# A change to a kernel

A Trainium2 kernel in Tile. Each change is traced through the code before it is run; then its result is given, and at the end why.

## The inputs

From the reference program:

~~~python
kernel_name = 'mk_hybrid_d2_jaxref_r8_1fa5bc'
~~~

The reference program's inputs, by name, type and shape:

~~~text
L0_attn_a_x: float32 [32, 256, 128]
L0_attn_a_ln_gamma: float32 [128]
L0_attn_a_ln_beta: float32 [128]
L0_attn_a_in_w_f: float32 [512, 128]
L0_attn_a_conv_w_f: float32 [256, 1, 4]
L0_attn_a_conv_b_f: float32 [256]
L0_attn_a_xp_w_f: float32 [40, 256]
L0_attn_a_dtp_w_f: float32 [256, 8]
L0_attn_a_dtp_b_f: float32 [256]
L0_attn_a_A_log_f: float32 [256, 16]
L0_attn_a_D_f: float32 [256]
L0_attn_a_out_w_f: float32 [128, 256]
L0_attn_a_in_w_b: float32 [512, 128]
L0_attn_a_conv_w_b: float32 [256, 1, 4]
L0_attn_a_conv_b_b: float32 [256]
L0_attn_a_xp_w_b: float32 [40, 256]
L0_attn_a_dtp_w_b: float32 [256, 8]
L0_attn_a_dtp_b_b: float32 [256]
L0_attn_a_A_log_b: float32 [256, 16]
L0_attn_a_D_b: float32 [256]
L0_attn_a_out_w_b: float32 [128, 256]
L0_attn_a_proj_w: float32 [128, 256]
L0_attn_a_proj_b: float32 [128]
L0_attn_b_A: float32 [128, 128]
L0_attn_b_B: float32 [128, 128]
L0_attn_b_C: float32 [128, 128]
L0_attn_b_gamma: float32 [128]
L0_attn_b_beta: float32 [128]
L0_ffn_dw_kernel: float32 [128, 1, 3]
L0_ffn_dw_bias: float32 [128]
L0_ffn_pw_w: float32 [128, 128]
L0_ffn_pw_b: float32 [128]
L0_ffn_router_w: float32 [8, 128]
L0_ffn_router_b: float32 [8]
L0_ffn_expert_w: float32 [8, 128, 128]
L0_ffn_expert_b: float32 [8, 128]
L0_ffn_out_w: float32 [128, 128]
L0_ffn_out_b: float32 [128]
L0_ffn_norm_w: float32 [128]
L0_ffn_ff_down_w: float32 [32, 128]
L0_ffn_ff_down_b: float32 [32]
L0_ffn_ff_up_w: float32 [128, 32]
L0_ffn_ff_up_b: float32 [128]
L1_attn_a_qkv_w: float32 [128, 384]
L1_attn_a_qkv_b: float32 [384]
L1_attn_a_rq_w: float32 [128, 32]
L1_attn_a_rq_b: float32 [32]
L1_attn_a_rkv_w: float32 [128, 64]
L1_attn_a_rkv_b: float32 [64]
L1_attn_a_rout_w: float32 [32, 128]
L1_attn_a_rout_b: float32 [128]
L1_attn_a_out_w: float32 [128, 128]
L1_attn_a_out_b: float32 [128]
L1_attn_a_gl_w: float32 [8, 1]
L1_attn_a_gr_w: float32 [8, 1]
L1_attn_b_Wq: float32 [128, 128]
L1_attn_b_Wk: float32 [128, 128]
L1_attn_b_Wv: float32 [128, 128]
L1_attn_b_Wo: float32 [128, 128]
L1_ffn_ln_gamma: float32 [128]
L1_ffn_ln_beta: float32 [128]
L1_ffn_router_w: float32 [128, 8]
L1_ffn_gate_up_w: float32 [8, 128, 1024]
L1_ffn_down_w: float32 [8, 512, 128]
L1_ffn_shared_gate_up_w: float32 [128, 256]
L1_ffn_shared_down_w: float32 [128, 128]
~~~

## The kernel

This version passes the check below. Parts that the changes do not touch are left out, as marked.

~~~python
from contextlib import ExitStack
import ml_dtypes
import numpy as np
import concourse.bacc as bacc
import concourse.bass as bass
import concourse.tile as tile
from concourse import mybir
from concourse._compat import with_exitstack
from concourse.bass_utils import run_bass_kernel_spmd
F32 = mybir.dt.float32
BF16 = mybir.dt.bfloat16
AF = mybir.ActivationFunctionType
ALU = mybir.AluOpType
AX = mybir.AxisListType
PSUM = bass.MemoryType.PSUM
P = 128
B, L = 32, 256
NT = B * L
CH = 512
NCH = NT // CH
DI, DS, DTR, DCONV = 256, 16, 8, 4
E = 8
H, HD = 16, 8
LH, NLAT = 4, 64
FF = 512
NEG = -1.0e30
SCALE = float(1.0 / np.sqrt(HD))
class Packed:
    def __init__(self):
        self.parts, self.at, self.n = [], {}, 0
    def add(self, name, a):
        a = np.asarray(a)
        a = a.reshape(a.shape[0], -1)
        self.parts.append(a)
        self.at[name] = (self.n, a.shape[0], a.shape[1])
        self.n += a.shape[1]
    def array(self, rows):
        out = np.zeros((rows, self.n), np.float32)
        for (start, r, w), a in zip(self.at.values(), self.parts):
            out[:r, start : start + w] = a
        return out
    def view(self, t, name):
        start, r, w = self.at[name]
        return t[0:r, start : start + w]
def halves(v):
    v = np.asarray(v)
    return np.moveaxis(v.reshape(2, P, *v.shape[1:]), 0, 1)
def col(v):
    return np.asarray(v).reshape(-1, 1)
def spaced(w, x):
    w = np.asarray(w)
    out = np.zeros((w.shape[0], 8, 16), np.float32)
    out[:, :, :HD] = w.reshape(w.shape[0], 2, 8, HD)[:, x]
    return out.reshape(w.shape[0], P)
def pack_inputs(i):
    mam, com, att, row, taps = (Packed() for _ in range(5))
# ... lines 57 to 132 left out
def shape_constants():
# ... lines 134 to 139 left out
    c1.add("rev", np.tile(np.arange(E, 0, -1, dtype=np.float32), (P, 4)))
    feat = np.arange(P)
    par = (feat[:, None] // 16) % 2 == np.arange(2)[None]
    c1.add("par", par.astype(np.float32))
    c1.add("ninth", (feat[:, None] % 16 == HD).astype(np.float32))
    for x in range(2):
        pk, dn = np.zeros((2, 8, 16, H, HD), np.float32)
# ... lines 147 to 150 left out
        c1.add(f"den{x}", dn.reshape(P, P))
    c1.add("lheads", (np.arange(32)[:, None] // HD == np.arange(LH)[None]).astype(np.float32))
    rv = np.zeros((P, 2, 32), np.float32)
    for pr in range(2):
# ... lines 155 to 157 left out
    c1.add("rvmask", rv)
    half = HD // 2
    inv = np.float32(10000.0) ** (-np.arange(half, dtype=np.float32) * np.float32(2.0) / np.float32(HD))
    ang = (np.arange(L, dtype=np.float32)[:, None] * inv[None]).astype(np.float32)
    at = (feat % HD) // 2
    used = (feat % 16 < HD)[:, None]
    cos = np.cos(ang)[:, at].T * used
    sin = np.sin(ang)[:, at].T * np.where(feat % 2 == 0, -1.0, 1.0)[:, None] * used
    c1.add("cosq", cos * SCALE)
    c1.add("sinq", sin * SCALE)
    c1.add("cosk", cos)
    c1.add("sink", sin)
    q = np.arange(P)[:, None]
    k = np.arange(L)[None]
    def add_mask(allowed, reps):
        return np.tile(np.where(allowed, 0.0, NEG), (1, reps))
    q1 = q + P
    first = (k < q)[:, :P]
    window = (k < q1) & (k >= q1 - P) & (k >= 1)
    lat = np.arange(NLAT)[None]
    kk, qq = np.arange(P)[:, None], np.arange(L)[None]
    before = np.where(qq < P, kk < qq, (kk >= qq - P) & (kk >= 1))
    masks = np.concatenate(
        [
            np.eye(P),
            add_mask(first, 4),
            add_mask(window, 2),
            add_mask(before, 2),
            add_mask((kk < qq)[:, :P], 4),
            add_mask((k <= q)[:, :P], 4),
            add_mask((kk <= qq)[:, :P], 4),
            add_mask(lat < q // 4, LH),
            add_mask(lat < q1 // 4, LH),
        ],
        axis=1,
    ).astype(ml_dtypes.bfloat16)
    return c, c1, masks
@with_exitstack
def hybrid_kernel(ctx: ExitStack, tc, x_d, out_d, d, packs):
    nc = tc.nc
    mam, com, att, row, tap, cst, cst1 = (packs[k] for k in ("mam", "com", "att", "row", "tap", "cst", "cst1"))
    keep = ctx.enter_context(tc.tile_pool(name="keep", bufs=1))
    xs = [keep.tile([P, CH], F32, name=f"x{c}") for c in range(NCH)]
    cst_t = keep.tile([P, cst.n], F32, name="cst_t")
    com_t = keep.tile([P, com.n], F32, name="com_t")
    row_t = keep.tile([P, row.n], F32, name="row_t")
# ... lines 204 to 208 left out
    def K(name):
        return cst.view(cst_t, name) if name in cst.at else cst1.view(late_t["cst1"], name)
    def W(name):
        return com.view(com_t, name) if name in com.at else att.view(late_t["att"], name)
    def R(name):
        s, _, w = row.at[name]
        return row_t[:, s : s + w]
    ident = K("ident")
    def two(ap):
        return ap.rearrange("p (b t) -> p b t", b=2)
    def spread_rstd(pool, ps, sq, eps):
        vps = ps.tile([P, CH], F32, tag="m", name="vps")
        for t in range(4):
            nc.tensor.matmul(vps[:, t : t + 1], sq[:, t * P : (t + 1) * P], K("mean"), start=True, stop=True)
        var = pool.tile([P, 4], F32, tag="ln_var", name="var")
        nc.vector.tensor_scalar_add(var, vps[:, 0:4], eps)
        rstd = pool.tile([P, 4], F32, tag="ln_rstd", name="rstd")
        nc.gpsimd.tensor_tensor(rstd, var, K("mhalf"), ALU.pow)
        rb = ps.tile([P, CH], F32, tag="m", name="rb")
# ... lines 228 to 232 left out
    def norm(pool, ps, src):
        cps = ps.tile([P, CH], F32, tag="m", name="cps")
        nc.tensor.matmul(cps, K("center"), src, start=True, stop=True)
        sq = pool.tile([P, CH], F32, tag="ln_sq", name="sq")
        nc.scalar.activation(sq, cps, AF.Square)
        xc = pool.tile([P, CH], F32, tag="ln_xc", name="xc")
        nc.scalar.copy(xc, cps)
        return xc, spread_rstd(pool, ps, sq, 1e-5)
    def layernorm_steps(pool, ps, src, out):
        cps = ps.tile([P, CH], F32, tag="m", name="cps")
        nc.tensor.matmul(cps, K("center"), src, start=True, stop=True)
        sq = pool.tile([P, CH], F32, tag="ln_sq", name="sq", bufs=1)
        nc.scalar.activation(sq, cps, AF.Square)
        xc = pool.tile([P, CH], F32, tag="ln_xc", name="xc", bufs=1)
        nc.scalar.copy(xc, cps)
        yield
        vps = ps.tile([P, CH], F32, tag="m", name="vps")
        for t in range(4):
            nc.tensor.matmul(vps[:, t : t + 1], sq[:, t * P : (t + 1) * P], K("mean"), start=True, stop=True)
        var = pool.tile([P, 4], F32, tag="ln_var", name="var")
        nc.vector.tensor_scalar_add(var, vps[:, 0:4], 1e-5)
        rstd = pool.tile([P, 4], F32, tag="ln_rstd", name="rstd")
        nc.gpsimd.tensor_tensor(rstd, var, K("mhalf"), ALU.pow)
        yield
        rb = ps.tile([P, CH], F32, tag="m", name="rb")
# ... lines 258 to 262 left out
        yield
    def layernorm(pool, ps, src, out):
        xc, rb = norm(pool, ps, src)
        nc.vector.tensor_mul(out, xc, rb)
    with ExitStack() as ph:
        wp = ph.enter_context(tc.tile_pool(name="mw", bufs=1))
        p1 = ph.enter_context(tc.tile_pool(name="m1", bufs=1))
        ps = ph.enter_context(tc.tile_pool(name="mps", bufs=2, space=PSUM))
        mam_t = wp.tile([P, mam.n], F32, name="mam_t")
        nc.scalar.dma_start(mam_t, d["mam"])
        tap_t = p1.tile([P, tap.n], F32, name="tap_t")
        nc.scalar.dma_start(tap_t, d["tap"].partition_broadcast(P))
        nc.gpsimd.dma_start(com_t, d["com"])
        def M(name):
            return mam.view(mam_t, name)
        wconv, A = {}, {}
        for s in "fb":
            wconv[s] = wp.tile([P, DCONV, DI], F32, name="wconv" + s)
# ... lines 281 to 284 left out
            ea = wp.tile([P, 2, DS], F32, name="ea" + s)
            nc.scalar.activation(ea.rearrange("p h n -> p (h n)"), M("A_log" + s), AF.Exp)
            A[s] = wp.tile([P, 2, DS], F32, name="A" + s)
            nc.vector.tensor_scalar_mul(A[s], ea, -1.0)
        PAD = DCONV - 1
        xnp = p1.tile([P, B, L + 2 * PAD], F32, name="xnp")
        nc.gpsimd.memset(xnp[:, :, 0:PAD], 0.0)
        nc.gpsimd.memset(xnp[:, :, L + PAD : L + 2 * PAD], 0.0)
        with tc.tile_pool(name="mln", bufs=3) as lp:
            for c in range(NCH):
                xin = lp.tile([P, CH], F32, tag="xin", name="xin")
# ... lines 296 to 298 left out
                t = lp.tile([P, CH], F32, tag="ln_t", name="t")
                nc.vector.scalar_tensor_tensor(t, xc, M("g"), rb, ALU.mult, ALU.mult)
                nc.vector.tensor_scalar_add(xnp[:, 2 * c : 2 * c + 2, PAD : PAD + L], two(t), M("b"))
        p2 = ph.enter_context(tc.tile_pool(name="m2", bufs=2))
        p3 = ph.enter_context(tc.tile_pool(name="m3", bufs=3))
        for c in range(NCH):
            bb = slice(2 * c, 2 * c + 2)
            act, gate = {}, {}
            for s in "fb":
                act[s] = p2.tile([P, 2, CH], F32, tag="act" + s, name="act" + s)
                gate[s] = p2.tile([P, 2, CH], F32, tag="gate" + s, name="gate" + s, bufs=1)
                for h in range(2):
                    ips = ps.tile([P, CH], F32, tag="m", name="ips")
# ... lines 312 to 321 left out
                    zps = ps.tile([P, CH], F32, tag="m", name="zps")
# ... lines 323 to 331 left out
            for s in "fb":
                NX = DTR + 2 * DS
                xp = M("xp" + s).rearrange("p (h r) -> p h r", h=2)
                dps = ps.tile([P, CH], F32, tag="m", name="dps")
                for h in range(2):
                    nc.tensor.matmul(dps[0:NX, :], xp[:, h, :], act[s][:, h, :], start=(h == 0), stop=(h == 1))
                xdbl = p2.tile([NX, CH], F32, tag="xdbl", name="xdbl")
                nc.scalar.copy(xdbl, dps[0:NX, :])
                delta = p2.tile([P, 2, CH], F32, tag="delta", name="delta")
                du = p2.tile([P, 2, CH], F32, tag="du", name="du")
                for h in range(2):
                    tps = ps.tile([P, CH], F32, tag="m", name="tps")
# ... lines 344 to 347 left out
                    pos = p2.tile([P, CH], F32, tag="sp_pos", name="pos", bufs=1)
                    nc.scalar.activation(pos, tps, AF.Relu, bias=bias)
                    u = p2.tile([P, CH], F32, tag="sp_u", name="u", bufs=1)
                    nc.scalar.activation(u, tps, AF.Abs, bias=bias)
                    nc.scalar.activation(u, u, AF.Exp, scale=-1.0)
                    w = p2.tile([P, CH], F32, tag="sp_w", name="w", bufs=1)
                    nc.gpsimd.tensor_scalar_add(w, u, 1.0)
                    lg = p2.tile([P, CH], F32, tag="sp_lg", name="lg", bufs=1)
# ... lines 356 to 361 left out
                yps = [ps.tile([P, CH], F32, tag="y", name=f"yps{h}") for h in range(2)]
                for n in range(DS):
                    bps = ps.tile([P, CH], F32, tag="bc", name="bps")
# ... lines 365 to 367 left out
                    bsb = p3.tile([P, CH], F32, tag="bsb", name="bsb")
                    nc.scalar.copy(bsb, bps)
                    cps = ps.tile([P, CH], F32, tag="cc", name="cps")
# ... lines 371 to 377 left out
                    for h in range(2):
                        dA = p3.tile([P, CH], F32, tag="dA", name="dA")
                        nc.scalar.activation(dA, delta[:, h, :], AF.Exp, scale=A[s][:, h, n : n + 1])
                        dBu = p3.tile([P, CH], F32, tag="dBu", name="dBu")
                        nc.gpsimd.tensor_mul(dBu, du[:, h, :], bsb)
                        hs = p3.tile([P, CH], F32, tag="hs", name="hs")
# ... lines 384 to 389 left out
                y = p2.tile([P, 2, CH], F32, tag="y", name="y", bufs=1)
# ... lines 391 to 396 left out
                ops = ps.tile([P, CH], F32, tag="m", name="ops")
                for h in range(2):
                    nc.tensor.matmul(ops, ow[:, h, :], y[:, h, :], start=(h == 0), stop=(h == 1))
                ydir[s] = p2.tile([P, CH], F32, tag="ydir" + s, name="ydir" + s, bufs=1)
                nc.scalar.copy(ydir[s], ops)
            pw = M("proj").rearrange("p (h o) -> p h o", h=2)
            pps = ps.tile([P, CH], F32, tag="m", name="pps")
# ... lines 404 to 406 left out
    late = ctx.enter_context(tc.tile_pool(name="late", bufs=1))
    late_t["cst1"] = late.tile([P, cst1.n], F32, name="cst1_t")
    late_t["att"] = late.tile([P, att.n], F32, name="att_t")
    mask_t = late.tile([P, d["masks"].shape[1]], BF16, name="mask_t")
# ... lines 411 to 413 left out
    identb = mask_t[:, 0:P]
    pwf = late.tile([P, 3, P], F32, name="pwf")
    pwb = late.tile([P, 1], F32, name="pwb")
    rqbs = late.tile([32, 1], F32, name="rqbs")
    with tc.tile_pool(name="prep", bufs=1, space=PSUM) as pp:
        for j in range(3):
            nc.vector.tensor_scalar_mul(pwf[:, j, :], W("pw"), W("dw")[:, j : j + 1])
        bps = pp.tile([P, CH], F32, name="bps")
# ... lines 422 to 424 left out
    def route(pool, ps, src, weight, bias):
        lps = ps.tile([P, CH], F32, tag="m", name="lps")
# ... lines 427 to 430 left out
        def new(tag, shape=(P, 4, E)):
            return pool.tile(list(shape), F32, tag="rt_" + tag, name="rt_" + tag)
        def wide(ap):
            return ap.unsqueeze(2).to_broadcast([P, 4, E])
# ... lines 435 to 441 left out
        def best(v, tag):
            top = new("top" + tag, (P, 4))
            nc.vector.tensor_reduce(top, v, AX.X, ALU.max)
            eq = new("eq" + tag)
            nc.vector.tensor_tensor(eq, v, wide(top), ALU.is_equal)
            nc.vector.tensor_mul(eq, eq, rev)
            first = new("first" + tag, (P, 4))
            nc.vector.tensor_reduce(first, eq, AX.X, ALU.max)
            one = new("one" + tag)
            nc.vector.tensor_tensor(one, eq, wide(first), ALU.is_equal)
            return top, one
# ... lines 453 to 468 left out
    def spread_weight(ps, rw, e, bufs):
        wps = ps.tile([P, CH], F32, tag="w", name="wps", bufs=bufs)
        for t in range(4):
            nc.tensor.matmul(
                wps[:, t * P : (t + 1) * P], rw[:, t, e : e + 1].to_broadcast([P, P]), ident, start=True, stop=True
            )
        return wps
    def l0_ffn():
        with ExitStack() as ph:
            p2 = ph.enter_context(tc.tile_pool(name="f0", bufs=2))
            p3 = ph.enter_context(tc.tile_pool(name="f0b", bufs=3))
            ps = ph.enter_context(tc.tile_pool(name="f0ps", bufs=2, space=PSUM))
            exp_w = W("exp_w").rearrange("p (e o) -> p e o", e=E)
            for c in range(NCH):
                x = xs[c]
                xp = p2.tile([P, 2, L + 2], F32, tag="xp", name="xp")
# ... lines 485 to 488 left out
                cps = ps.tile([P, CH], F32, tag="e", name="cps")
                for j in range(3):
                    nc.tensor.matmul(cps, pwf[:, j, :], xp[:, :, j : j + L], start=(j == 0), stop=(j == 2))
                x1 = p2.tile([P, CH], F32, tag="x1", name="x1")
# ... lines 493 to 495 left out
                comb = p2.tile([P, CH], F32, tag="comb", name="comb")
                for e in range(E):
                    eps = ps.tile([P, CH], F32, tag="e", name="eps")
                    nc.tensor.matmul(eps, exp_w[:, e, :], x1, start=True, stop=True)
                    ye = p3.tile([P, CH], F32, tag="ye", name="ye")
# ... lines 501 to 507 left out
                ops = ps.tile([P, CH], F32, tag="o", name="ops")
                nc.tensor.matmul(ops, W("f0_out"), comb, start=True, stop=True)
                t = p2.tile([P, CH], F32, tag="t", name="t")
                nc.vector.scalar_tensor_tensor(t, ops, W("f0_out_b"), x1, ALU.add, ALU.add)
                sq = p2.tile([P, CH], F32, tag="ln_sq", name="sq")
                nc.scalar.activation(sq, t, AF.Square)
                rr = spread_rstd(p2, ps, sq, 1e-6)
                hh = p2.tile([P, CH], F32, tag="hh", name="hh")
                nc.vector.scalar_tensor_tensor(hh, t, W("norm_w"), rr, ALU.mult, ALU.mult)
                dps = ps.tile([P, CH], F32, tag="o", name="dps")
                nc.tensor.matmul(dps[0:32, :], W("ffd"), hh, start=True, stop=True)
                gl = p2.tile([32, CH], F32, tag="gl", name="gl")
                nc.scalar.activation(gl, dps[0:32, :], AF.Gelu, bias=W("ffd_b"))
                ups = ps.tile([P, CH], F32, tag="o", name="ups")
# ... lines 522 to 524 left out
    def rnn():
        with ExitStack() as ph:
            p1 = ph.enter_context(tc.tile_pool(name="r1", bufs=1))
            p2 = ph.enter_context(tc.tile_pool(name="r2", bufs=2))
            ps = ph.enter_context(tc.tile_pool(name="rps", bufs=2, space=PSUM))
            xin = p1.tile([P, B, L], F32, name="xin")
            hs = p1.tile([P, L, B], F32, name="hs")
# ... lines 532 to 534 left out
            G = CH // B
            for g in range(L // G):
                hps = ps.tile([P, G, B], F32, tag="h", name="hps")
                nc.tensor.matmul(
# ... lines 539 to 541 left out
                    start=True,
                    stop=False,
                    skip_group_check=True,
                )
                for j in range(G):
                    t = g * G + j
                    if t:
                        nc.tensor.matmul(
                            hps[:, j, :], W("rnnA"), hs[:, t - 1, :], start=False, stop=True, skip_group_check=True
                        )
                    nc.scalar.activation(hs[:, t, :], hps[:, j, :], AF.Tanh)
            for c in range(NCH):
                bb = slice(2 * c, 2 * c + 2)
                yps = ps.tile([P, CH], F32, tag="y", name="yps")
                nc.tensor.matmul(yps, W("rnnC"), hs[:, :, bb].rearrange("p t b -> p b t"), start=True, stop=True)
                o = p2.tile([P, CH], F32, tag="o", name="o")
                nc.vector.tensor_add(two(o), two(yps), xin[:, bb, :])
                xc, rb = norm(p2, ps, o)
                y = p2.tile([P, CH], F32, tag="yo", name="y")
                nc.vector.scalar_tensor_tensor(y, xc, W("rnn_g"), rb, ALU.mult, ALU.mult)
                nc.vector.scalar_tensor_tensor(xs[c], y, W("rnn_b"), xs[c], ALU.add, ALU.add)
    def pipeline(make, every):
        active, c, n = [], 0, 0
        while c < NCH or active:
            if c < NCH and n % every == 0:
                active.append(make(c))
                c += 1
            n += 1
            for g in list(active):
                if next(g, "end") == "end":
                    active.remove(g)
    T = 4
    def rows(r):
        return slice(32 * r, 32 * r + 32)
    def add_mask(o, m, start=False):
        nc.tensor.matmul(o, identb, m, start=start, stop=not start, skip_group_check=True)
    def halfmask(o, m, low):
        o3 = o.rearrange("p (j k) -> p j k", j=2)
        if m.shape[1] == CH:
            add_mask(o, m)
        else:
            add_mask(o3[:, :, 0:P] if low else o3[:, :, P:L], m.rearrange("p (j k) -> p j k", j=2))
    def by_parity(pool, src, tag):
        t = pool.tile([P, 2, CH], F32, tag=tag, name=tag)
        for j in range(2):
            nc.vector.tensor_scalar_mul(t[:, j, :], src, K("par")[:, j : j + 1])
        return t
    def attend(pools, qT, kT, kb, values, nms, masks, out):
        p2, p3, ps = pools
        m_q0, m_q1, m_k0, m_k1 = masks
        def bank(tag):
            return ps.tile([P, CH], F32, tag=tag, name=tag, bufs=3 if tag == "s" else 2)
        for b in range(2):
            q0, q1 = slice(b * L, b * L + P), slice(b * L + P, (b + 1) * L)
            cut = slice(b * L, (b + 1) * L)
            n0, n1 = (t.rearrange("p (x h f) -> p x h f", x=2, h=8)[:, :, :, HD] for t in nms[b])
            for half in range(2):
                for r in (2 * half, 2 * half + 1):
                    s0 = bank("s")
                    add_mask(s0, m_q0, start=True)
                    for x in range(2):
                        nc.tensor.matmul(
                            s0[:, x * L : (x + 1) * L],
                            qT[x][rows(r), q0],
                            kb[x][rows(r), :, q0],
                            start=False,
                            stop=True,
                            skip_group_check=True,
                        )
                    nc.vector.tensor_reduce(
                        n0[:, :, 2 * r : 2 * r + 2],
                        s0.rearrange("p (x j k) -> p x j k", x=2, j=2),
# ... lines 614 to 618 left out
            for x in range(2):
                for half in range(2):
                    for r in (2 * half, 2 * half + 1):
                        s1 = bank("s")
                        nc.tensor.matmul(
                            s1,
                            qT[x][rows(r), q1],
                            kb[x][rows(r), :, cut],
                            start=True,
                            stop=False,
                            skip_group_check=True,
                        )
                        halfmask(s1, m_q1, False)
                        nc.vector.tensor_reduce(
                            n1[:, x, 2 * r : 2 * r + 2],
                            s1.rearrange("p (j k) -> p j k", j=2),
# ... lines 635 to 639 left out
        qb = []
        for x in range(2):
            nt = ps.tile([P, CH], F32, tag="m", name="nt")
            for b in range(2):
                for j in range(2):
                    at = b * L + j * P
                    nc.tensor.transpose(nt[:, at : at + P], nms[b][j][:, x * P : (x + 1) * P], ident)
            qn = p2.tile([P, CH], F32, tag="qn", name="qn", bufs=1)
            nc.vector.tensor_add(qn, nt, qT[x])
            qb.append(by_parity(p2, qn, f"qb{x}"))
            yield
        vbs = []
        for b in range(2):
            vbs.append(values(b))
            yield
        avs = []
        for x in range(2):
            av = ps.tile([P, CH], F32, tag="av", name="av", bufs=1)
            e1 = p3.tile([P, T, 2, 2, P], F32, tag="e", name="e1", bufs=3)
            for half in range(2):
                for r in (2 * half, 2 * half + 1):
                    t1 = bank("t")
                    add_mask(t1, m_k1, start=True)
                    for b in range(2):
                        k1 = slice(b * L + P, (b + 1) * L)
                        nc.tensor.matmul(
                            t1[:, b * L : (b + 1) * L],
                            kT[x][rows(r), k1],
                            qb[x][rows(r), :, k1],
                            start=False,
                            stop=True,
                            skip_group_check=True,
                        )
                    nc.scalar.activation(e1[:, r], t1.rearrange("p (b j k) -> p b j k", b=2, j=2), AF.Exp)
                yield
            for b in range(2):
                k0, cut = slice(b * L, b * L + P), slice(b * L, (b + 1) * L)
                e0 = p3.tile([P, T, 2, L], F32, tag="e", name="e0", bufs=3)
                for half in range(2):
                    for r in (2 * half, 2 * half + 1):
                        t0 = bank("t")
                        nc.tensor.matmul(
                            t0,
                            kT[x][rows(r), k0],
                            qb[x][rows(r), :, cut],
                            start=True,
                            stop=False,
                            skip_group_check=True,
                        )
                        halfmask(t0, m_k0, True)
                        nc.scalar.activation(e0[:, r], t0.rearrange("p (j k) -> p j k", j=2), AF.Exp)
                    yield
                for j in range(2):
                    for i in range(2):
                        for r in range(T):
                            nc.tensor.matmul(
                                av[rows(r), b * L + j * P : (b + 1) * L],
                                vbs[b][j][:, 8 * x + 2 * r + i, :],
                                e0[:, r, i, :] if j == 0 else e1[:, r, b, i, :],
                                start=(i == 0 and j == 0),
                                stop=(i == 1 and j == 1),
                                skip_group_check=True,
                                tile_position=(0, 32 * r),
                            )
            t = p2.tile([P, CH], F32, tag=f"avs{x}", name=f"avs{x}", bufs=1)
            nc.scalar.copy(t, av)
            avs.append(t)
            yield
        dps = ps.tile([P, CH], F32, tag="m", name="dps")
        for x in range(2):
            nc.tensor.matmul(dps, K(f"den{x}"), avs[x], start=(x == 0), stop=(x == 1))
        rden = p2.tile([P, CH], F32, tag="rden", name="rden", bufs=1)
        nc.vector.reciprocal(rden, dps)
        yield
        ops = ps.tile([P, CH], F32, tag="m", name="ops")
# ... lines 715 to 718 left out
    def attention_buffers(pool):
        vbs, nms = [], []
        for n in range(8):
            v = pool.tile([P, H, 32], F32, name=f"vb{n}")
            nc.gpsimd.memset(v, 0.0)
            pair = v.rearrange("p (g i) f -> p g (i f)", i=2)
            for at in (HD, 32 + 16 + HD):
                nc.gpsimd.memset(pair[:, :, at : at + 1], 1.0)
            vbs.append(v)
        for n in range(4):
            m = pool.tile([P, 2 * P], F32, name=f"nm{n}")
            nc.gpsimd.memset(m, 0.0)
            nms.append(m)
        def of(c):
            k = 4 * (c % 2)
            return [vbs[k : k + 2], vbs[k + 2 : k + 4]], [nms[0:2], nms[2:4]]
        return of
    def project_values(ps, src, weight, bias, vb):
        for j in range(2):
            vps = ps.tile([P, CH], F32, tag="m", name="vps")
            nc.tensor.matmul(vps[:, 0:P], src[:, j * P : (j + 1) * P], weight, start=True, stop=True)
            flat = vb[j].rearrange("p h f -> p (h f)")
            diag = bass.AP(flat.tensor, flat.offset, [list(flat.ap[0]), [64, 8], [48, 2], [1, HD]])
            v3 = vps[:, 0:P].rearrange("p (g i f) -> p g i f", g=8, i=2)
            if bias is None:
                nc.vector.tensor_copy(diag, v3)
            else:
                nc.vector.tensor_add(diag, v3, bias.rearrange("p (g i f) -> p g i f", g=8, i=2))
    mo = P
    m_first, m_window, m_before, m_firstT, m_causal, m_causalT, m_lat = (
        mask_t[:, mo + n * 512 : mo + (n + 1) * 512] for n in range(7)
    )
    masks_a = (m_first, m_window, m_before, m_firstT)
    masks_b = (m_causal, m_causal[:, 0:L], m_causalT[:, 0:L], m_causalT)
    def l1_attn_a():
        with ExitStack() as ph:
            p1 = ph.enter_context(tc.tile_pool(name="a1", bufs=1))
            p2 = ph.enter_context(tc.tile_pool(name="a2", bufs=2))
            p3 = ph.enter_context(tc.tile_pool(name="a3", bufs=2))
            ps = ph.enter_context(tc.tile_pool(name="aps", bufs=2, space=PSUM))
            buffers = attention_buffers(p1)
            bq, bk = p1.tile([P, 2], F32, name="bq"), p1.tile([P, 2], F32, name="bk")
# ... lines 761 to 763 left out
            def latents(xin, lat):
                pool4 = p2.tile([P, 2 * NLAT], F32, tag="pool4", name="pool4")
                nc.vector.tensor_reduce(pool4, xin.rearrange("p (l f) -> p l f", f=4), AX.X, ALU.add)
                pool8 = p2.tile([P, 2, 2, NLAT], F32, tag="pool8", name="pool8")
                nc.gpsimd.tensor_copy(
                    pool8, pool4.rearrange("p (b l) -> p b l", b=2).unsqueeze(2).to_broadcast([P, 2, 2, NLAT])
                )
                rps = ps.tile([P, CH], F32, tag="m", name="rps")
                nc.tensor.matmul(rps[0:32, :], W("rq"), xin, start=True, stop=True)
                rq = p2.tile([32, CH], F32, tag="rq", name="rq", bufs=1)
                nc.scalar.activation(rq, rps[0:32, :], AF.Identity, bias=rqbs, scale=SCALE)
                yield
                kps = ps.tile([P, CH], F32, tag="m", name="kps")
                nc.tensor.matmul(kps[0:32, 0 : 2 * NLAT], W("rkv")[:, 0:32], pool4, start=True, stop=True)
                rk = p2.tile([32, 2 * NLAT], F32, tag="rk", name="rk")
                nc.scalar.activation(rk, kps[0:32, 0 : 2 * NLAT], AF.Identity, bias=W("rk_b"), scale=0.25)
                rkbs, rvbs = [], []
                for b in range(2):
                    rkb = p2.tile([32, LH, NLAT], F32, tag="rkb", name="rkb")
                    nc.gpsimd.tensor_mul(
                        rkb,
                        rk[:, b * NLAT : (b + 1) * NLAT].unsqueeze(1).to_broadcast([32, LH, NLAT]),
# ... lines 786 to 789 left out
                for b in range(2):
                    vps = ps.tile([P, CH], F32, tag="m", name="vps")
# ... lines 792 to 798 left out
                    rv = p2.tile([P, 32], F32, tag="rv", name="rv")
                    nc.vector.scalar_tensor_tensor(rv, vps[:, 0:32], 0.25, R("rv_b"), ALU.mult, ALU.add)
                    rvb = p2.tile([P, 2, 32], F32, tag="rvb", name="rvb")
# ... lines 802 to 808 left out
                def spread(ap):
                    return ap.unsqueeze(2).to_broadcast([P, 2 * LH, NLAT])
                prs, pts = [], []
                for b in range(2):
                    sps = ps.tile([P, CH], F32, tag="m", name="sps")
# ... lines 814 to 823 left out
                    nmax = p2.tile([P, 2 * LH], F32, tag="lnmax", name="nmax")
                    nc.vector.tensor_reduce(nmax, s3, AX.X, ALU.max, negate=True)
                    pr = p2.tile([P, 2 * LH, NLAT], F32, tag="lpr", name="pr")
# ... lines 827 to 830 left out
                for b in range(2):
                    pr = prs[b]
                    den = p2.tile([P, 2 * LH], F32, tag="lden", name="den")
# ... lines 834 to 837 left out
                for b in range(2):
                    tps = ps.tile([P, 2, L], F32, tag="m", name="tps")
# ... lines 840 to 847 left out
                    pt = p2.tile([P, 2, L], F32, tag="lpt", name="pt")
                    nc.scalar.copy(pt, tps)
                    pts.append(pt)
                    yield
                lps = ps.tile([P, CH], F32, tag="m", name="lps")
# ... lines 853 to 861 left out
                nc.scalar.copy(lat, lps[0:32, :])
                nc.gpsimd.memset(two(lat)[:, :, 0:4], 0.0)
                yield
            def chunk(c):
                x = xs[c]
                xin = p2.tile([P, CH], F32, tag="xin", name="xin", bufs=3)
                yield from layernorm_steps(p2, ps, x, xin)
                qT, kT, kb = [], [], []
                for y in range(2):
                    for n, full, bias in (("q", qT, bq), ("k", kT, bk)):
                        pps = ps.tile([P, CH], F32, tag="m", name="pps")
                        nc.tensor.matmul(pps, W(f"a{n}{y}"), xin, start=True, stop=True)
                        t = p2.tile([P, CH], F32, tag=f"{n}T{y}", name=f"{n}T{y}", bufs=2 if n == "q" else 3)
                        nc.scalar.activation(
                            t, pps, AF.Identity, bias=bias[:, y : y + 1], scale=SCALE if n == "q" else 1.0
                        )
                        full.append(t)
                        if n == "k":
                            kb.append(by_parity(p2, t, f"kb{y}"))
                        yield
                local = p2.tile([P, CH], F32, tag="local", name="local", bufs=1)
                lat = p2.tile([32, CH], F32, tag="lat", name="lat", bufs=1)
                side = latents(xin, lat)
                vbs, nms = buffers(c)
                def values(b):
                    project_values(ps, xin[:, b * L : (b + 1) * L], W("wv"), R("bv"), vbs[b])
                    return vbs[b]
                for k, _ in enumerate(attend((p2, p3, ps), qT, kT, kb, values, nms, masks_a, local)):
                    if k > 14:
                        next(side, None)
                    yield
                for _ in side:
                    yield
                nc.gpsimd.memset(two(local)[:, :, 0:1], 0.0)
                rps = ps.tile([P, CH], F32, tag="m", name="rps")
                nc.tensor.matmul(rps, W("rout"), lat, start=True, stop=True)
                rem = p2.tile([P, CH], F32, tag="rem", name="rem", bufs=1)
                nc.scalar.activation(rem, rps, AF.Identity, bias=W("rout_b"))
                yield
                gps = ps.tile([P, CH], F32, tag="m", name="gps")
                nc.tensor.matmul(gps, W("gl"), local, start=True, stop=False)
                nc.tensor.matmul(gps, W("gr"), rem, start=False, stop=True)
                gt = p2.tile([P, CH], F32, tag="gt", name="gt", bufs=1)
                nc.scalar.activation(gt, gps, AF.Tanh, scale=0.5)
                nc.gpsimd.tensor_sub(local, local, rem)
                yield
                nc.vector.tensor_scalar(gt, gt, 0.5, 0.5, ALU.mult, ALU.add)
# ... lines 909 to 911 left out
                ops = ps.tile([P, CH], F32, tag="m", name="ops")
# ... lines 913 to 916 left out
    def l1_attn_b():
        with ExitStack() as ph:
            p1 = ph.enter_context(tc.tile_pool(name="c1", bufs=1))
            p2 = ph.enter_context(tc.tile_pool(name="c2", bufs=2))
            p3 = ph.enter_context(tc.tile_pool(name="c3", bufs=2))
            ps = ph.enter_context(tc.tile_pool(name="cps", bufs=2, space=PSUM))
            buffers = attention_buffers(p1)
            def chunk(c):
                x = xs[c]
                xin = p2.tile([P, CH], F32, tag="xin", name="xin", bufs=3)
                yield from layernorm_steps(p2, ps, x, xin)
                rot, kb = {}, []
                for y in range(2):
                    for n in "qk":
                        t = p2.tile([P, CH], F32, tag=f"rot{n}{y}", name=f"rot{n}{y}", bufs=2 if n == "q" else 3)
                        u = p2.tile([P, CH], F32, tag="rot2", name="u")
                        for w, tab, dst in ((f"W{n}{y}", "cos" + n, t), (f"W{n}s{y}", "sin" + n, u)):
                            rps = ps.tile([P, CH], F32, tag="m", name="rps")
                            nc.tensor.matmul(rps, W(w), xin, start=True, stop=True)
                            nc.vector.tensor_mul(two(dst), two(rps), K(tab).unsqueeze(1).to_broadcast([P, 2, L]))
                        if n == "q":
                            nc.gpsimd.tensor_add(t, t, u)
                        else:
                            nc.vector.scalar_tensor_tensor(t, u, K("ninth"), t, ALU.add, ALU.add)
                            kb.append(by_parity(p2, t, f"kb{y}"))
                        rot[n, y] = t
                        yield
                o = p2.tile([P, CH], F32, tag="o", name="o")
                vbs, nms = buffers(c)
                def values(b):
                    project_values(ps, xin[:, b * L : (b + 1) * L], W("Wv"), None, vbs[b])
                    return vbs[b]
                yield from attend(
                    (p2, p3, ps), *([rot[n, y] for y in range(2)] for n in "qk"), kb, values, nms, masks_b, o
                )
                ops = ps.tile([P, CH], F32, tag="m", name="ops")
# ... lines 953 to 956 left out
    def l1_ffn(last):
        with ExitStack() as ph:
            p2 = ph.enter_context(tc.tile_pool(name="g2", bufs=2))
            p3 = ph.enter_context(tc.tile_pool(name="g3", bufs=3))
            ps = ph.enter_context(tc.tile_pool(name="gps", bufs=2, space=PSUM))
            wp = ph.enter_context(tc.tile_pool(name="gw", bufs=1))
            gu, dn = [], []
            for e in range(E):
                gu.append(wp.tile([P, 2 * FF], F32, name=f"gu{e}"))
                dn.append(wp.tile([P, FF // P, P], F32, name=f"dn{e}"))
                nc.sync.dma_start(gu[e], d["gu"][:, e, :])
                nc.sync.dma_start(dn[e], d["dn"][:, e, :, :])
            for c in range(NCH):
                x = xs[c]
                xin = p2.tile([P, CH], F32, tag="xin", name="xin")
                layernorm(p2, ps, x, xin)
                xc, rb = norm(p2, ps, xin)
                xn = p2.tile([P, CH], F32, tag="xn", name="xn")
# ... lines 975 to 977 left out
                acc = ps.tile([P, CH], F32, tag="acc", name="acc", bufs=1)
                def block(wg, wu, wd, xu, start, stop):
                    g_ps = ps.tile([P, CH], F32, tag="g", name="g_ps")
                    nc.tensor.matmul(g_ps, wg, xn, start=True, stop=True)
                    u_ps = ps.tile([P, CH], F32, tag="u", name="u_ps")
                    nc.tensor.matmul(u_ps, wu, xu, start=True, stop=True)
                    s = p3.tile([P, CH], F32, tag="s", name="s")
                    nc.vector.tensor_scalar(s, g_ps, -10.0, 10.0, ALU.max, ALU.min)
                    nc.scalar.activation(s, s, AF.Silu)
                    hh = p3.tile([P, CH], F32, tag="hh", name="hh")
                    nc.vector.tensor_mul(hh, s, u_ps)
                    nc.tensor.matmul(acc, wd, hh, start=start, stop=stop)
                block(W("sgu")[:, 0:P], W("sgu")[:, P : 2 * P], W("sdn"), xn, True, False)
                for e in range(E):
                    wps = spread_weight(ps, rw, e, 1)
                    xu = p2.tile([P, CH], F32, tag="xu", name="xu")
# ... lines 994 to 1013 left out
def kernel(**inputs):
    i = {k: np.asarray(v) for k, v in inputs.items()}
    mam, com, att, row, tap, gu, dn = pack_inputs(i)
    cst, cst1, masks = shape_constants()
# ... lines 1018 to 1031 left out
    d = {
        n: nc.dram_tensor(f"in_{n}", a.shape, BF16 if n == "masks" else F32, kind="ExternalInput").ap()
        for n, a in arrays.items()
    }
    out = nc.dram_tensor("out_0", (P, NT), F32, kind="ExternalOutput").ap()
# ... lines 1037 to 1043 left out
~~~

## The check

Each version is built for the chip and then run in the instruction-level simulator with its race detector on. The run must end, and the outputs must be finite and agree with the reference within bounds. A version can fail by a data race, a semaphore race, a deadlock, NaN or inf, wrong values, a read of memory that it has not written, or a refusal by the build. The simulator fills memory that was never written with NaN and refuses most reads of bytes that still belong to an earlier tile. Tile gives a tile its slot at its first write; tiles of one tag take their slots in the order in which the code first writes them, while other ready work may be reordered; a deadlock over slots is found when the kernel is built. The race detector takes semaphore waits and drains, with what follows from them, as order. Queue order serves between TensorE's matmuls and transposes, except in the row-tile case below; on another engine it does not order a compute instruction's write after an earlier compute instruction's read, whatever the distance. It also counts as data races, when nothing orders them, two engines on one PSUM bank and 32-partition quadrant, reads included; two matmuls from different row tiles of one tiling mode into one bank and quadrant; and two Pool instructions in which different Q7 cores both read or both write the same 16 partitions, the cores being counted from each operand's start partition. A wait on an engine's compute instruction covers its earlier compute instructions. Most reads of SBUF or PSUM bytes last written under another tensor's name are refused, padding included.

## Change 1, to the kernel above

~~~diff
--- before.py
+++ after.py
@@ -1,4 +1,5 @@
 from contextlib import ExitStack
+from typing import Any, NamedTuple
 import ml_dtypes
 import numpy as np
 import concourse.bacc as bacc
@@ -25,6 +26,11 @@
 FF = 512
 NEG = -1.0e30
 SCALE = float(1.0 / np.sqrt(HD))
+class Masks(NamedTuple):
+    first: Any
+    second: Any
+    window: bool
+    own: int
 class Packed:
     def __init__(self):
         self.parts, self.at, self.n = [], {}, 0
@@ -175,19 +181,15 @@
     first = (k < q)[:, :P]
     window = (k < q1) & (k >= q1 - P) & (k >= 1)
     lat = np.arange(NLAT)[None]
-    kk, qq = np.arange(P)[:, None], np.arange(L)[None]
-    before = np.where(qq < P, kk < qq, (kk >= qq - P) & (kk >= 1))
     masks = np.concatenate(
         [
             np.eye(P),
             add_mask(first, 4),
             add_mask(window, 2),
-            add_mask(before, 2),
-            add_mask((kk < qq)[:, :P], 4),
             add_mask((k <= q)[:, :P], 4),
-            add_mask((kk <= qq)[:, :P], 4),
             add_mask(lat < q // 4, LH),
             add_mask(lat < q1 // 4, LH),
+            add_mask(k <= q1, 2),
         ],
         axis=1,
     ).astype(ml_dtypes.bfloat16)
@@ -573,65 +575,68 @@
     T = 4
     def rows(r):
         return slice(32 * r, 32 * r + 32)
-    def add_mask(o, m, start=False):
-        nc.tensor.matmul(o, identb, m, start=start, stop=not start, skip_group_check=True)
-    def halfmask(o, m, low):
-        o3 = o.rearrange("p (j k) -> p j k", j=2)
-        if m.shape[1] == CH:
-            add_mask(o, m)
-        else:
-            add_mask(o3[:, :, 0:P] if low else o3[:, :, P:L], m.rearrange("p (j k) -> p j k", j=2))
-    def by_parity(pool, src, tag):
-        t = pool.tile([P, 2, CH], F32, tag=tag, name=tag)
+    def add_mask(o, m):
+        nc.tensor.matmul(o, identb, m, start=True, stop=False, skip_group_check=True)
+    def keep_where(e, n, base, sign):
+        nc.gpsimd.affine_select(
+            e, e, [[0, n], [sign, P]], ALU.is_gt, 0.0, base=base, channel_multiplier=-sign
+        )
+    def end_of(steps):
+        try:
+            next(steps)
+        except StopIteration as e:
+            return e.value
+        raise AssertionError("a step was left")
+    def by_parity(pool, src, tag, bufs):
+        t = pool.tile([P, 2, CH], F32, tag=tag, name=tag, bufs=bufs)
         for j in range(2):
             nc.vector.tensor_scalar_mul(t[:, j, :], src, K("par")[:, j : j + 1])
         return t
     def attend(pools, qT, kT, kb, values, nms, masks, out):
         p2, p3, ps = pools
-        m_q0, m_q1, m_k0, m_k1 = masks
+        m_q0, m_q1 = masks.first, masks.second
         def bank(tag):
             return ps.tile([P, CH], F32, tag=tag, name=tag, bufs=3 if tag == "s" else 2)
         for b in range(2):
             q0, q1 = slice(b * L, b * L + P), slice(b * L + P, (b + 1) * L)
             cut = slice(b * L, (b + 1) * L)
             n0, n1 = (t.rearrange("p (x h f) -> p x h f", x=2, h=8)[:, :, :, HD] for t in nms[b])
-            for half in range(2):
-                for r in (2 * half, 2 * half + 1):
-                    s0 = bank("s")
-                    add_mask(s0, m_q0, start=True)
-                    for x in range(2):
+            for pair in ((0, 1), (2, 3)):
+                s0 = [bank("s") for r in pair]
+                for o in s0:
+                    add_mask(o, m_q0)
+                for x in range(2):
+                    for o, r in zip(s0, pair):
                         nc.tensor.matmul(
-                            s0[:, x * L : (x + 1) * L],
+                            o[:, x * L : (x + 1) * L],
                             qT[x][rows(r), q0],
                             kb[x][rows(r), :, q0],
                             start=False,
                             stop=True,
                             skip_group_check=True,
                         )
+                for o, r in zip(s0, pair):
                     nc.vector.tensor_reduce(
                         n0[:, :, 2 * r : 2 * r + 2],
-                        s0.rearrange("p (x j k) -> p x j k", x=2, j=2),
+                        o.rearrange("p (x j k) -> p x j k", x=2, j=2),
                         AX.X,
                         ALU.max,
                         negate=True,
                     )
                 yield
             for x in range(2):
-                for half in range(2):
-                    for r in (2 * half, 2 * half + 1):
-                        s1 = bank("s")
+                for pair in ((0, 1), (2, 3)):
+                    s1 = [bank("s") for r in pair]
+                    for o in s1:
+                        add_mask(o, m_q1)
+                    for o, r in zip(s1, pair):
                         nc.tensor.matmul(
-                            s1,
-                            qT[x][rows(r), q1],
-                            kb[x][rows(r), :, cut],
-                            start=True,
-                            stop=False,
-                            skip_group_check=True,
+                            o, qT[x][rows(r), q1], kb[x][rows(r), :, cut], start=False, stop=True, skip_group_check=True
                         )
-                        halfmask(s1, m_q1, False)
+                    for o, r in zip(s1, pair):
                         nc.vector.tensor_reduce(
                             n1[:, x, 2 * r : 2 * r + 2],
-                            s1.rearrange("p (j k) -> p j k", j=2),
+                            o.rearrange("p (j k) -> p j k", j=2),
                             AX.X,
                             ALU.max,
                             negate=True,
@@ -646,65 +651,91 @@
                     nc.tensor.transpose(nt[:, at : at + P], nms[b][j][:, x * P : (x + 1) * P], ident)
             qn = p2.tile([P, CH], F32, tag="qn", name="qn", bufs=1)
             nc.vector.tensor_add(qn, nt, qT[x])
-            qb.append(by_parity(p2, qn, f"qb{x}"))
+            qb.append(by_parity(p2, qn, f"qb{x}", 2))
             yield
         vbs = []
         for b in range(2):
             vbs.append(values(b))
             yield
         avs = []
-        for x in range(2):
-            av = ps.tile([P, CH], F32, tag="av", name="av", bufs=1)
-            e1 = p3.tile([P, T, 2, 2, P], F32, tag="e", name="e1", bufs=3)
-            for half in range(2):
-                for r in (2 * half, 2 * half + 1):
-                    t1 = bank("t")
-                    add_mask(t1, m_k1, start=True)
-                    for b in range(2):
-                        k1 = slice(b * L + P, (b + 1) * L)
+        def later_keys(x):
+            e1 = p3.tile([P, T, 2, 2, P], F32, tag="e1", name="e1")
+            for pair in ((0, 1), (2, 3)):
+                t1 = [bank("t") for r in pair]
+                for b in range(2):
+                    k1 = slice(b * L + P, (b + 1) * L)
+                    for o, r in zip(t1, pair):
                         nc.tensor.matmul(
-                            t1[:, b * L : (b + 1) * L],
+                            o[:, b * L : (b + 1) * L],
                             kT[x][rows(r), k1],
                             qb[x][rows(r), :, k1],
-                            start=False,
+                            start=True,
                             stop=True,
                             skip_group_check=True,
                         )
-                    nc.scalar.activation(e1[:, r], t1.rearrange("p (b j k) -> p b j k", b=2, j=2), AF.Exp)
-                yield
-            for b in range(2):
-                k0, cut = slice(b * L, b * L + P), slice(b * L, (b + 1) * L)
-                e0 = p3.tile([P, T, 2, L], F32, tag="e", name="e0", bufs=3)
-                for half in range(2):
-                    for r in (2 * half, 2 * half + 1):
-                        t0 = bank("t")
+                for o, r in zip(t1, pair):
+                    nc.scalar.activation(e1[:, r], o.rearrange("p (b j k) -> p b j k", b=2, j=2), AF.Exp)
+                yield
+            keep_where(e1.rearrange("p r b j k -> p (r b j) k"), 4 * T, masks.own, 1)
+            return e1
+        def earlier_keys(x, b):
+            k0, cut = slice(b * L, b * L + P), slice(b * L, (b + 1) * L)
+            e0 = p3.tile([P, T, 2, L], F32, tag="e0", name="e0")
+            for pair in ((0, 1), (2, 3)):
+                t0 = [bank("t") for r in pair]
+                for o, r in zip(t0, pair):
+                    nc.tensor.matmul(
+                        o, kT[x][rows(r), k0], qb[x][rows(r), :, cut], start=True, stop=True, skip_group_check=True
+                    )
+                for o, r in zip(t0, pair):
+                    nc.scalar.activation(e0[:, r], o.rearrange("p (j k) -> p j k", j=2), AF.Exp)
+                yield
+            e = e0.rearrange("p r j q -> p (r j) q")
+            keep_where(e[:, :, 0:P], 2 * T, masks.own, 1)
+            if masks.window:
+                keep_where(e[:, :, P:L], 2 * T, 1, -1)
+                nc.gpsimd.memset(e[0:1, :, P : P + 1], 0.0)
+            return e0
+        def weigh(av, x, b, e0, e1):
+            for j in range(2):
+                for i in range(2):
+                    for r in range(T):
                         nc.tensor.matmul(
-                            t0,
-                            kT[x][rows(r), k0],
-                            qb[x][rows(r), :, cut],
-                            start=True,
-                            stop=False,
+                            av[rows(r), b * L + j * P : (b + 1) * L],
+                            vbs[b][j][:, 8 * x + 2 * r + i, :],
+                            e0[:, r, i, :] if j == 0 else e1[:, r, b, i, :],
+                            start=(i == 0 and j == 0),
+                            stop=(i == 1 and j == 1),
                             skip_group_check=True,
+                            tile_position=(0, 32 * r),
                         )
-                        halfmask(t0, m_k0, True)
-                        nc.scalar.activation(e0[:, r], t0.rearrange("p (j k) -> p j k", j=2), AF.Exp)
-                    yield
-                for j in range(2):
-                    for i in range(2):
-                        for r in range(T):
-                            nc.tensor.matmul(
-                                av[rows(r), b * L + j * P : (b + 1) * L],
-                                vbs[b][j][:, 8 * x + 2 * r + i, :],
-                                e0[:, r, i, :] if j == 0 else e1[:, r, b, i, :],
-                                start=(i == 0 and j == 0),
-                                stop=(i == 1 and j == 1),
-                                skip_group_check=True,
-                                tile_position=(0, 32 * r),
-                            )
+        def finish(x, av, e0, e1):
+            weigh(av, x, 1, e0, e1)
             t = p2.tile([P, CH], F32, tag=f"avs{x}", name=f"avs{x}", bufs=1)
             nc.scalar.copy(t, av)
             avs.append(t)
+        last = None
+        for x in range(2):
+            step = later_keys(x)
+            next(step)
+            if last:
+                finish(*last)
             yield
+            next(step)
+            yield
+            e1 = end_of(step)
+            e0 = yield from earlier_keys(x, 0)
+            av = ps.tile([P, CH], F32, tag="av", name="av", bufs=1)
+            step = earlier_keys(x, 1)
+            next(step)
+            yield
+            weigh(av, x, 0, e0, e1)
+            next(step)
+            yield
+            last = (x, av, end_of(step), e1)
+        yield
+        finish(*last)
+        yield
         dps = ps.tile([P, CH], F32, tag="m", name="dps")
         for x in range(2):
             nc.tensor.matmul(dps, K(f"den{x}"), avs[x], start=(x == 0), stop=(x == 1))
@@ -745,11 +776,9 @@
             else:
                 nc.vector.tensor_add(diag, v3, bias.rearrange("p (g i f) -> p g i f", g=8, i=2))
     mo = P
-    m_first, m_window, m_before, m_firstT, m_causal, m_causalT, m_lat = (
-        mask_t[:, mo + n * 512 : mo + (n + 1) * 512] for n in range(7)
-    )
-    masks_a = (m_first, m_window, m_before, m_firstT)
-    masks_b = (m_causal, m_causal[:, 0:L], m_causalT[:, 0:L], m_causalT)
+    m_first, m_window, m_causal, m_lat = (mask_t[:, mo + n * 512 : mo + (n + 1) * 512] for n in range(4))
+    masks_a = Masks(m_first, m_window, True, 0)
+    masks_b = Masks(m_causal, mask_t[:, mo + 4 * 512 : mo + 5 * 512], False, 1)
     def l1_attn_a():
         with ExitStack() as ph:
             p1 = ph.enter_context(tc.tile_pool(name="a1", bufs=1))
@@ -877,7 +906,7 @@
                         )
                         full.append(t)
                         if n == "k":
-                            kb.append(by_parity(p2, t, f"kb{y}"))
+                            kb.append(by_parity(p2, t, f"kb{y}", 1))
                         yield
                 local = p2.tile([P, CH], F32, tag="local", name="local", bufs=1)
                 lat = p2.tile([32, CH], F32, tag="lat", name="lat", bufs=1)
@@ -938,7 +967,7 @@
                             nc.gpsimd.tensor_add(t, t, u)
                         else:
                             nc.vector.scalar_tensor_tensor(t, u, K("ninth"), t, ALU.add, ALU.add)
-                            kb.append(by_parity(p2, t, f"kb{y}"))
+                            kb.append(by_parity(p2, t, f"kb{y}", 1))
                         rot[n, y] = t
                         yield
                 o = p2.tile([P, CH], F32, tag="o", name="o")
~~~

### Trace

1. The diff in order.
   - `Masks` is added, with fields `first, second, window, own`.
   - `shape_constants` drops three 512-wide masks (`before`, `kk < qq`, `kk <= qq`) and adds `k <= q1` at the end.
   - `add_mask` now always starts a group; `halfmask` is gone. `keep_where` (a Pool `affine_select` on `e`) and `end_of` are new.
   - `by_parity` takes `bufs`: `kb0`/`kb1` go from 2 to 1, while `qb0`/`qb1` stay at 2.
   - In the row-max part, s0 and s1 banks are handled in pairs, mask first.
   - Tag `e` (3 slots) becomes `e1` and `e0` (2 each). The t banks lose their mask matmuls and Pool zeroes `e` after the Exp.
   - `weigh` and `finish` are delayed and `av` is allocated later.
   - Mask slices and both `kb` callers are updated.

2. Mask columns. After `np.eye(P)` the blocks are first 4x128, window 2x256, causal 4x128, the two latent ones 4x64 + 4x64, and `k <= q1` 2x256: five blocks of 512. `range(4)` gives first, window, causal, lat; `mo + 4 * 512` gives the last. `m_first` is unchanged: for q = 0, `k < q` allows no key. The indices agree.

3. Score banks. For pair (0,1), tag "s" gives two of its three banks. `add_mask` writes all 512 columns with start=True, then x = 0 and x = 1 add columns 0:256 and 256:512 with start=False. Each bank receives one 32-row tile r besides the full-array mask matmul, and r = 0 and r = 1 go to different banks. The next pair takes bank 3 and then the bank whose reduce is finished. Mask first or last gives the same sum up to rounding. PSUM tags m 2, s 3, t 2, av 1 make 8 banks. No conflict is seen here.

4. t1 banks. Two start=True matmuls write columns 0:256 and 256:512 of one bank. By the Trainium skill's PSUM page, `first_mm` clears bits and leaves the data, so the second start does not harm the finished first half. Both use the same row tile r. Nothing accumulates there afterwards.

5. Does the Pool select reproduce the old masks? With sign 1, the value is base - p + q, kept where > 0. own = 0 keeps k < q and own = 1 keeps k <= q. For the window, sign -1 and base 1 keep 1 + p - q' > 0, that is p >= q'. Key 0 then survives only at q' = 0, and `memset(e[0:1, :, P : P + 1], 0.0)` removes it. `e1` viewed as "(r b j) k" has 4*2*2 = 16 = 4 * T groups; `e0` has 8 = 2 * T. Operands are SBUF, so Pool may touch them. The zero pattern is equivalent for every query with at least one allowed key.

6. Slots of e. One tile is 4*2*256*4 = 8192 bytes. The old total was 24 KiB, the new one 32 KiB; `kb` gives back 2 x 4 KiB, and the masks shrink by 2 x 1024 bytes. The total does not grow. Within a chunk, e1(x=1) is first written while e1(x=0) awaits `finish`: two slots. e0(0,0) is read by `weigh` before `finish`, which precedes e0(1,0), so two slots suffice. av(0) is copied in `finish` before av(1) is first written.

7. Can `kb` with one slot cycle between chunks? In l1_attn_a, `kb0` is written in the segment after four yields and read until the last s1 group, about 14 pipeline steps later. It is enough that chunk c+1 reaches its own `kb0` after that. The `every` passed to `pipeline` is in left-out lines of l1_attn_a and l1_attn_b, so this stays open.

8. `finish(*last)` carries `(x, av, e0, e1)` in parameter order. `end_of` catches StopIteration after two nexts on a two-yield generator. In `later_keys`, the select runs at the third next. In `yield from earlier_keys(x, 0)` the return value is taken. Generator control is right.

9. What value reaches Exp now? The max is taken over masked scores and stored negated (`negate=True`). In variant a, at query 0 of each batch, all 128 keys carry NEG. In fp32, -1e30 plus a moderate score is about -1e30, so n0 = about +1e30. `nt` transposes it into the ninth feature row of each head, `qn = nt + qT`, and `by_parity` multiplies by 1 for the matching head. The key side must supply 1 in that row (its `bk` fill is in left-out lines of l1_attn_a; `K("ninth")` shows the same device in b).

10. Before, t0 for query 0 was s + 1e30 through the query row plus -1e30 through `halfmask(t0, m_k0, True)`, about 0, and Exp gave about 1. Now the mask matmul is gone: for x = 0, b = 0, r = 0, column 0 of t0 is about 1e30. `nc.scalar.activation(e0[:, r], ..., AF.Exp)` writes +inf there. This occurs in chunk 0, for every head, on any schedule.

11. Does a later line rescue it? `keep_where` replaces the inf by 0.0 before the matmul, so `av` stays finite. But now all keys of query 0 are 0, so the ones column of `vb` also sums to 0. `dps` column 0 is 0, and `nc.vector.reciprocal(rden, dps)` gives inf again; multiplying a zero numerator by it would give NaN. Later `nc.gpsimd.memset(two(local)[:, :, 0:1], 0.0)` overwrites that column, so the final output may well be finite. The intermediates are not.

12. Variant b has own = 1 and `k <= q`: the diagonal is always allowed, so the max is an ordinary score. A future key's score exceeds it by a modest difference; the exponent should be finite for ordinary data. Query P of variant a has keys 1..127 and is finite too.

13. Weighing. The select pattern, PSUM groups and in-chunk slots hold. The single `kb` slot depends on an unseen interval and would be met at the build. The printed lines lead on every schedule to an infinite Exp at query 0 in variant a and then to a reciprocal of zero. The final memset leaves a chance that only outputs matter, yet a non-finite Exp result on the way counts as a failure. The forecast is a stop on inf at the first `e0` Exp of l1_attn_a.

Verdict before the run: it produces NaN or inf (chance of passing: 30 in 100).

### Result

The version produced NaN or inf.

~~~text
NonfiniteError: dt.float32@t_23214_set:[[512, 128], [1, 512]]_acted has 256 nonfinite elements, 0.390625%
~~~

## Trying a fix

Steps 10 and 11 found it. The message's 256 nonfinite elements of 128 x 512 fit query 0's column in both halves `j` of one `e0[:, r]`. This repair gives query 0 an ordinary row maximum through `first` and leaves one nonzero weight for `dps`; neither half alone suffices.

~~~diff
--- before.py
+++ after.py
@@ -179,5 +179,5 @@
         return np.tile(np.where(allowed, 0.0, NEG), (1, reps))
     q1 = q + P
-    first = (k < q)[:, :P]
+    first = ((k < q) | (q == 0))[:, :P]
     window = (k < q1) & (k >= q1 - P) & (k >= 1)
     lat = np.arange(NLAT)[None]
@@ -696,4 +696,5 @@
                 keep_where(e[:, :, P:L], 2 * T, 1, -1)
                 nc.gpsimd.memset(e[0:1, :, P : P + 1], 0.0)
+                nc.gpsimd.memset(e[0:1, :, 0:1], 1.0)
             return e0
         def weigh(av, x, b, e0, e1):
~~~

Query 0's maximum becomes an ordinary score, so its Exp stays near or below 1. Key 0 then carries weight 1, `dps` is nonzero there, and the later memset of `local` discards that column as before. No slot or bank is added, and the new memset starts at partition 0 like its neighbour. The remaining risks are a race the early stop hid and overflow at an unmasked key; both look small. Chance of passing: 83 in 100.

The patched version passed the check.

The run confirms a finite, correct result in the simulator; it was not run on a chip. The patch cures the fault: query 0 gets a finite maximum and a nonzero denominator, the latter through `den{x}`, whose fill is in left-out lines. "neither half alone suffices" follows from the printed code, but no run tested either hunk alone. The price is one more Pool memset per `e0` in variant a. Variant b needs no such mend, as its diagonal is always allowed.

## Why change 1 failed

The rule is the checker's ban on a nonfinite result of an activation, such as this Exp. The base version met it because `halfmask(t0, m_k0, True)` added -1e30 back before the Exp, which left every key of query 0 a weight of about 1 and so a nonzero denominator.

On a chip, by the printed code, the bad values stay in query 0's columns, which `nc.gpsimd.memset(two(local)[:, :, 0:1], 0.0)` overwrites before `gl` reads them, so only the checker likely objects (not run; the end of `attend` is left out).

The trace in hindsight. The forecast before the change was right. Steps 9 and 10 decided it; step 11 found the zero denominator, which the added memset to 1.0 in the patched version removes, though no run showed that fault by itself.

Step 7 is false in "read until the last s1 group, about 14 pipeline steps later": the last groups have x = 1 and read `kb1`. The last read of `kb0` is in the tenth of twelve pairs, 12 steps after its write if each s1 pair ends in one `yield`, which is in left-out lines. Its doubt about the single `kb` slot is settled for build and simulator, since the patched version keeps it.

Step 7 rested on the unseen `every`, step 9 on the left-out `bk` fill. Step 11's remark that the final output may be finite fits the code.

To carry over. When a change moves an additive mask from before an Exp to a select after it, check any row whose keys are all masked: its maximum is about the mask constant, so the Exp may overflow, and the select may leave a zero denominator. In every other row, too, the Exp of a masked key must stay finite, since the maximum no longer bounds its score.
